# Rebalancing the scan loop: chunk 3 of z moved to GpSimd, ScalarE piece work delayed one step, front pieces moved, ranking and one-hot ops merged

A Trainium2 kernel in raw Bass, reviewed for correctness before it was run.

## The reference

~~~python
import numpy as np
import jax
import jax.numpy as jnp
def _softmax(x, axis=-1):
    return jax.nn.softmax(x, axis=axis)
def _gelu(x):
    return jax.nn.gelu(x, approximate=True)
def _silu(x):
    return jax.nn.silu(x)
def _sigmoid(x):
    return jax.nn.sigmoid(x)
def _layernorm(x, axis=-1, eps=1e-05):
    m = jnp.mean(x, axis=axis, keepdims=True)
    v = jnp.var(x, axis=axis, keepdims=True)
    return (x - m) / jnp.sqrt(v + eps)
def _scatter_add(tgt, idx, src, axis=0):
    return tgt.at[idx].add(src)
def _segment_sum(src, seg, n):
    return jax.ops.segment_sum(src, seg, n)
kernel_name = 'mk_seq_postln_d1_jaxref_r8_4fed11'
def setup_inputs(seed: int=0):
    np.random.seed(seed)
    _w = jnp.asarray
    def _L0_attn_setup():
        import jax, jax.numpy as jnp
        import numpy as np
        B, L, DM = (2, 128, 256)
        DIN, N, DTR, K = (256, 16, 128, 4)
        key = jax.random.key(seed)
        ks = jax.random.split(key, 8)
        s = lambda k, sh: jax.random.normal(k, sh, jnp.float32) * 0.02
        A = jnp.tile(jnp.arange(1, N + 1, dtype=jnp.float32)[None, :], (DIN, 1))
        return {'x': jax.random.normal(ks[0], (B, L, DM), jnp.float32), 'W_in': s(ks[1], (DM, 2 * DIN)), 'conv_w': s(ks[2], (DIN, DIN, K)), 'conv_b': jnp.zeros((DIN,), jnp.float32), 'W_x': s(ks[3], (DIN, DTR + 2 * N)), 'W_dt': s(ks[4], (DTR, DIN)), 'b_dt': jnp.zeros((DIN,), jnp.float32), 'A_log': jnp.log(A), 'D': jnp.ones((DIN,), jnp.float32), 'W_out': s(ks[5], (DIN, DM))}
    _L0_attn_in = _L0_attn_setup()
    def _L0_ffn_setup():
        import jax, jax.numpy as jnp
        import numpy as np
        CAPACITY = 0.125
        HEAD_DIM = 128
        N_HEADS = 16
        N_KV_HEADS = 8
        ROPE_THETA = 10000.0
        EPS = 1e-06
        def _rms_norm(x, w):
            return x * jax.lax.rsqrt(jnp.mean(x * x, axis=-1, keepdims=True) + EPS) * w
        def _rotate_half(t):
            h = t.shape[-1] // 2
            return jnp.concatenate([-t[..., h:], t[..., :h]], axis=-1)
        key = jax.random.key(seed)
        ks = jax.random.split(key, 12)
        B, T, D = (4, 512, 256)
        I = 1024
        s = 0.02
        return {'hidden_states': jax.random.normal(ks[0], (B, T, D), jnp.float32), 'w_router': jax.random.normal(ks[1], (D,), jnp.float32) * s, 'wq': jax.random.normal(ks[2], (D, N_HEADS * HEAD_DIM), jnp.float32) * s, 'bq': jnp.zeros((N_HEADS * HEAD_DIM,), jnp.float32), 'wk': jax.random.normal(ks[3], (D, N_KV_HEADS * HEAD_DIM), jnp.float32) * s, 'bk': jnp.zeros((N_KV_HEADS * HEAD_DIM,), jnp.float32), 'wv': jax.random.normal(ks[4], (D, N_KV_HEADS * HEAD_DIM), jnp.float32) * s, 'bv': jnp.zeros((N_KV_HEADS * HEAD_DIM,), jnp.float32), 'wo': jax.random.normal(ks[5], (N_HEADS * HEAD_DIM, D), jnp.float32) * s, 'w_gate': jax.random.normal(ks[6], (D, I), jnp.float32) * s, 'w_up': jax.random.normal(ks[7], (D, I), jnp.float32) * s, 'w_down': jax.random.normal(ks[8], (I, D), jnp.float32) * s, 'ln1_w': jnp.ones((D,), jnp.float32), 'ln2_w': jnp.ones((D,), jnp.float32)}
    _L0_ffn_in = _L0_ffn_setup()
    _d = {'L0_attn_x': _L0_attn_in['x'], 'L0_attn_W_in': _L0_attn_in['W_in'], 'L0_attn_conv_w': _L0_attn_in['conv_w'], 'L0_attn_conv_b': _L0_attn_in['conv_b'], 'L0_attn_W_x': _L0_attn_in['W_x'], 'L0_attn_W_dt': _L0_attn_in['W_dt'], 'L0_attn_b_dt': _L0_attn_in['b_dt'], 'L0_attn_A_log': _L0_attn_in['A_log'], 'L0_attn_D': _L0_attn_in['D'], 'L0_attn_W_out': _L0_attn_in['W_out'], 'L0_ffn_w_router': _L0_ffn_in['w_router'], 'L0_ffn_wq': _L0_ffn_in['wq'], 'L0_ffn_bq': _L0_ffn_in['bq'], 'L0_ffn_wk': _L0_ffn_in['wk'], 'L0_ffn_bk': _L0_ffn_in['bk'], 'L0_ffn_wv': _L0_ffn_in['wv'], 'L0_ffn_bv': _L0_ffn_in['bv'], 'L0_ffn_wo': _L0_ffn_in['wo'], 'L0_ffn_w_gate': _L0_ffn_in['w_gate'], 'L0_ffn_w_up': _L0_ffn_in['w_up'], 'L0_ffn_w_down': _L0_ffn_in['w_down'], 'L0_ffn_ln1_w': _L0_ffn_in['ln1_w'], 'L0_ffn_ln2_w': _L0_ffn_in['ln2_w']}
    _x0 = _d['L0_attn_x']
    _d['L0_attn_x'] = jax.random.normal(jax.random.fold_in(jax.random.key(seed), 1), (4, 512, 256), dtype=_x0.dtype)
    del _x0
    return _d
def reference(L0_attn_x, L0_attn_W_in, L0_attn_conv_w, L0_attn_conv_b, L0_attn_W_x, L0_attn_W_dt, L0_attn_b_dt, L0_attn_A_log, L0_attn_D, L0_attn_W_out, L0_ffn_w_router, L0_ffn_wq, L0_ffn_bq, L0_ffn_wk, L0_ffn_bk, L0_ffn_wv, L0_ffn_bv, L0_ffn_wo, L0_ffn_w_gate, L0_ffn_w_up, L0_ffn_w_down, L0_ffn_ln1_w, L0_ffn_ln2_w):
    def _L0_attn_ref(x, W_in, conv_w, conv_b, W_x, W_dt, b_dt, A_log, D, W_out):
        import jax, jax.numpy as jnp
        import numpy as np
        B, L, DM = (2, 128, 256)
        DIN, N, DTR, K = (256, 16, 128, 4)
        b, l, _ = x.shape
        n = A_log.shape[1]
        dtr = W_dt.shape[0]
        xz = x @ W_in
        xc, r = jnp.split(xz, 2, axis=-1)
        xt = xc.transpose(0, 2, 1)
        xconv = jax.lax.conv_general_dilated(xt, conv_w, (1,), [(conv_w.shape[2] - 1, 0)], dimension_numbers=('NCH', 'OIH', 'NCH'))
        xs = (xconv + conv_b[None, :, None]).transpose(0, 2, 1)
        u = jax.nn.silu(xs)
        A = -jnp.exp(A_log)
        dbc = u @ W_x
        delta = jax.nn.softplus(dbc[..., :dtr] @ W_dt + b_dt)
        Bm = dbc[..., dtr:dtr + n]
        Cm = dbc[..., dtr + n:]
        deltaA = jnp.exp(jnp.einsum('bld,dn->lbdn', delta, A))
        deltaBu = jnp.einsum('bld,bln->lbdn', delta * u, Bm)
        def step(h, inp):
            dA, dBu, c = inp
            h = dA * h + dBu
            return (h, jnp.einsum('bdn,bn->bd', h, c))
        h0 = jnp.zeros((b, u.shape[-1], n), u.dtype)
        _, ys = jax.lax.scan(step, h0, (deltaA, deltaBu, Cm.transpose(1, 0, 2)))
        y = ys.transpose(1, 0, 2) + u * D
        out = y * jax.nn.silu(r)
        return out @ W_out + xs
    def _L0_ffn_ref(hidden_states, w_router, wq, bq, wk, bk, wv, bv, wo, w_gate, w_up, w_down, ln1_w, ln2_w):
        import jax, jax.numpy as jnp
        import numpy as np
        CAPACITY = 0.125
        HEAD_DIM = 128
        N_HEADS = 16
        N_KV_HEADS = 8
        ROPE_THETA = 10000.0
        EPS = 1e-06
        def _rms_norm(x, w):
            return x * jax.lax.rsqrt(jnp.mean(x * x, axis=-1, keepdims=True) + EPS) * w
        def _rotate_half(t):
            h = t.shape[-1] // 2
            return jnp.concatenate([-t[..., h:], t[..., :h]], axis=-1)
        B, T, D = hidden_states.shape
        k = max(1, int(T * CAPACITY))
        scores = jnp.einsum('btd,d->bt', hidden_states, w_router)
        _, idx = jax.lax.top_k(scores, k)
        idx = jnp.sort(idx, axis=-1)
        b = jnp.arange(B)[:, None]
        sel = hidden_states[b, idx]
        sel_scores = scores[b, idx]
        S = B * k
        x = sel.reshape(S, D)
        pos = idx.reshape(S)
        inv_freq = 1.0 / ROPE_THETA ** (jnp.arange(0, HEAD_DIM, 2, dtype=jnp.float32) / HEAD_DIM)
        ang = pos.astype(jnp.float32)[:, None] * inv_freq
        cos = jnp.concatenate([jnp.cos(ang), jnp.cos(ang)], axis=-1)[:, None, :]
        sin = jnp.concatenate([jnp.sin(ang), jnp.sin(ang)], axis=-1)[:, None, :]
        h = _rms_norm(x, ln1_w)
        q = (h @ wq + bq).reshape(S, N_HEADS, HEAD_DIM)
        kk = (h @ wk + bk).reshape(S, N_KV_HEADS, HEAD_DIM)
        v = (h @ wv + bv).reshape(S, N_KV_HEADS, HEAD_DIM)
        q = q * cos + _rotate_half(q) * sin
        kk = kk * cos + _rotate_half(kk) * sin
        rep = N_HEADS // N_KV_HEADS
        kk = jnp.repeat(kk, rep, axis=1)
        v = jnp.repeat(v, rep, axis=1)
        att = jnp.einsum('shd,thd->hst', q, kk) / np.sqrt(HEAD_DIM)
        causal = jnp.tril(jnp.ones((S, S), bool))
        att = jnp.where(causal[None], att, jnp.finfo(att.dtype).min)
        att = jax.nn.softmax(att, axis=-1)
        attn_out = jnp.einsum('hst,thd->shd', att, v).reshape(S, N_HEADS * HEAD_DIM) @ wo
        x1 = x + attn_out
        h2 = _rms_norm(x1, ln2_w)
        mlp = jax.nn.silu(h2 @ w_gate) * (h2 @ w_up) @ w_down
        processed = x1 + mlp
        gate = jax.nn.sigmoid(sel_scores).reshape(S, 1)
        gated = gate * processed + (1.0 - gate) * x
        output = hidden_states.at[b, idx].set(gated.reshape(B, k, D))
        return output
    x = L0_attn_x
    x = _layernorm(x + _L0_attn_ref(x, L0_attn_W_in, L0_attn_conv_w, L0_attn_conv_b, L0_attn_W_x, L0_attn_W_dt, L0_attn_b_dt, L0_attn_A_log, L0_attn_D, L0_attn_W_out), axis=-1)
    x = _layernorm(x + _L0_ffn_ref(x, L0_ffn_w_router, L0_ffn_wq, L0_ffn_bq, L0_ffn_wk, L0_ffn_bk, L0_ffn_wv, L0_ffn_bv, L0_ffn_wo, L0_ffn_w_gate, L0_ffn_w_up, L0_ffn_w_down, L0_ffn_ln1_w, L0_ffn_ln2_w), axis=-1)
    return x
_drawn_inputs = setup_inputs
def setup_inputs(seed=0):
    import zlib
    import numpy as np
    out = dict(_drawn_inputs(seed))
    spreads = {'L0_attn_conv_b': (0.0, 0.1),
     'L0_attn_b_dt': (0.0, 0.8),
     'L0_attn_D': (1.0, 0.6),
     'L0_ffn_bq': (0.0, 0.8),
     'L0_ffn_bk': (0.0, 0.8),
     'L0_ffn_bv': (0.0, 0.77),
     'L0_ffn_ln1_w': (1.0, 0.6),
     'L0_ffn_ln2_w': (1.0, 0.6)}
    factors = {'L0_attn_W_x': 8.0,
     'L0_attn_W_dt': 33.708,
     'L0_attn_A_log': 8.0,
     'L0_attn_W_out': 8.0,
     'L0_ffn_w_router': 4.34,
     'L0_ffn_wq': 8.0,
     'L0_ffn_wk': 8.0,
     'L0_ffn_wv': 6.99,
     'L0_ffn_wo': 4.197,
     'L0_ffn_w_gate': 8.0,
     'L0_ffn_w_up': 8.0,
     'L0_ffn_w_down': 8.0}
    for name, (base, spread) in spreads.items():
        noise = np.random.default_rng([zlib.crc32(name.encode()), seed]).standard_normal(out[name].shape)
        drawn = base * np.exp(spread * noise) if base else spread * noise
        out[name] = jnp.asarray(drawn.astype(out[name].dtype))
    for name, factor in factors.items():
        out[name] = (out[name] * factor).astype(out[name].dtype)
    return out
~~~

## The kernel before

This version passed the check below.

Parts that the change does not touch are left out, as marked.

~~~python
from contextlib import ExitStack
import numpy as np
import concourse.bass as bass
from concourse import mybir
F32 = mybir.dt.float32
BF16 = mybir.dt.bfloat16
ALU = mybir.AluOpType
ACT = mybir.ActivationFunctionType
AX = mybir.AxisListType
P = 128
HEAD_DIM = 128
N_HEADS = 16
N_KV = 8
CAPACITY = 0.125
ROPE_THETA = 10000.0
LN_EPS = 1e-5
RMS_EPS = 1e-6
ROUND = 1.5 * 2.0**23
TWO_PI = 2.0 * np.pi
LAG_TURN, LAG_MIX = 2, 3
LAG_OUT = (4, 9)
NEG = -1.0e38
FRONT_AT = {
    -24: ("xT0", "xT1"), -23: ("cv0a",), -22: ("cv0b",), -21: ("cv0c",), -20: ("cv0d",), -19: ("cv1a",),
    -18: ("cv1b",), -17: ("cv1c",), -16: ("cv1d",), -13: ("su", "r0", "r1"), -12: ("dt",), -11: ("bc",),
    -10: ("rs", "cr", "dl0", "dl1", "s1"), -9: ("s2",), -8: ("s3",), -7: ("s4",), -6: ("s5", "s6"),
    -4: ("du0", "du1"),
}
FIRST_FRONT = ("xT0", "xT1", "cv0a", "cv0b", "cv0c", "cv0d", "cv1a", "cv1b", "cv1c", "cv1d", "su", "dt", "bc",
               "cr", "dl0", "dl1", "rs", "s1", "r0", "r1", "s3")
EARLY = ("xT0", "xT1", "cv0a", "cv0b", "cv0c", "cv0d", "cv1a")
FIRST_BU = ("cv0c", "cv0d")
TAIL_AT = {
    2: ("y0", "y1", "g0", "g1"), 4: ("o0",), 5: ("o1",), 6: ("ls0", "ls1"), 7: ("lp0", "lp1"),
    8: ("la0", "la1"), 9: ("lx0", "lx1", "ld0", "ld1"), 10: ("sb",), 11: ("k0",), 12: ("k1",), 13: ("k2", "k3"),
    14: ("pf",), 15: ("ga", "cs"),
}
NORM_AT = {5: "hs", 6: "hp", 7: "hr", 8: "ht"}
LAST_TAIL = (
# ... lines 40 to 43 left out
NO_FILL = (
# ... lines 45 to 58 left out
def block_kernel(nc, x, W_in, conv_w, conv_b, W_x, W_dt, b_dt, A_log, D, W_out, w_router, wq, bq, wk, bk, wv, bv,
                 wo, w_gate, w_up, w_down, ln1_w, ln2_w, inv_freq, out):
    B, L, DM = x.shape
    DIN, NST = A_log.shape
    TAPS = conv_w.shape[2]
    DTR = W_dt.shape[0]
    FF = w_gate.shape[1]
    C = L // P
    KD = DM // P
    K = max(1, int(L * CAPACITY))
    S = B * K
    ST = S // P
    PAD = TAPS - 1
    NCOL = DM + 1
    HQK = N_HEADS + N_KV
    FC = FF // P
# ... lines 75 to 102 left out
    NQ = NST // 4
    QP = P // 4
    T_LAST = B * NST - 1
    NU = 2 * B * NST
    def tails(t):
        b, n = t // NST, t % NST
        return [(b - 1, piece) for piece in TAIL_AT.get(n, ())] if b >= 1 else []
    def fronts(t):
        late = {"cv1b": -16, "cv1c": -15, "cv1d": -14}
        return [(b, piece) for b in range(B - 1, 0, -1) for off in sorted(FRONT_AT) for piece in FRONT_AT[off]
                if b * NST + (late.get(piece, off) if b == 1 else off) == t and not (b == 1 and piece in EARLY)]
    def norms(t):
        return NORM_AT.get(t - (B - 1) * NST)
    add_pieces(0, FIRST_FRONT)
# ... lines 117 to 150 left out
    PUTS = B * C // 2 // ST
# ... lines 152 to 160 left out
    with ExitStack() as ctx:
        def sb(name, shape, dt=F32):
            return ctx.enter_context(nc.sbuf_tensor(name, shape, dt))
        def sem(name):
            return ctx.enter_context(nc.semaphore(name))
        bank = [ctx.enter_context(nc.psum_tensor(f"bank{i}", [P, 512], F32)) for i in range(8)]
# ... lines 167 to 214 left out
        NVEC = 5 * KD + N_HEADS + 2 * N_KV
# ... lines 216 to 218 left out
        BQ = 5 * KD
        BV = BQ + HQK
# ... lines 221 to 231 left out
        c_stage = nc.dram_tensor("c_stage", [B, NST, L], F32, kind="Internal").ap()
        b_rows = sb("b_rows", [P, 2, C, NST])
        fold = sb("fold", [P, QP])
        NDA, NBU, NH, NZ, NCW = 4, 4, 4, 2, 2
        KB, NDW = 4 * KD, 12
        BU_BANK, Y_BANK = (0, 2, 3, 1), (4, 5)
        Z_ALL = NZ * 4 * C * DM
# ... lines 239 to 250 left out
        z = sb("z", [P, C, DM])
        compared = z[:].rearrange("p c d -> p (c d)").bitcast(BF16).rearrange("p (c j) -> p c j", c=C)
        stats = sb("stats", [P, C, 6])
        mv = sb("mv", [P, B, C, 2])
        rstd = sb("rstd", [P, B, C])
        shift = sb("shift", [P, B, C])
        x1 = sb("x1", [P, C, NCOL])
        x1_stage = nc.dram_tensor("x1_stage", [B, P, C, DM], F32, kind="Internal").ap()
        junk = sb("junk", [P, 2, L], BF16)
        h_buf = sb("h", [P, ST * DM + KD * S])
        score_diag = sb("score_diag", [P, C, P])
        ranks = sb("ranks", [P, 3, C])
        offset = sb("offset", [P, C])
        chosen = sb("chosen", [P, C])
        place = sb("place", [P, C])
        onehot = sb("onehot", [P, B // 2, C, 2 * K])
        sel = sb("sel", [P, ST, NCOL])
        cosT = sb("cosT", [P, S])
        sinT = sb("sinT", [P, S])
        ss = sb("ss", [P, ST])
        rrms = sb("rrms", [P, ST])
        top = sb("top", [P, N_HEADS, 2])
        bias = sb("bias", [P, N_HEADS, 2])
        sums = sb("sums", [P, N_HEADS, 2])
        rsum = sb("rsum", [P, N_HEADS, 2])
# ... lines 276 to 285 left out
        NQK = 4
# ... lines 287 to 311 left out
        silu_ready = sem("silu_ready")
        res_ready = sem("res_ready")
        sp_exp = sem("sp_exp")
        sp_one = sem("sp_one")
        sp_log = sem("sp_log")
        sp_max = sem("sp_max")
        sp_rest = sem("sp_rest")
        du_ready = sem("du_ready")
        scanned = sem("scanned")
        delta_ready = sem("delta_ready")
        z_act = sem("z_act")
        z_dve = sem("z_dve")
        bu_filled = sem("bu_filled")
        weighed = sem("weighed")
        summed = sem("summed")
        y_taken = sem("y_taken")
        in_delta = [sem(f"in_delta{i}") for i in range(KB)]
        x1_stored = sem("x1_stored")
        x1_loaded = sem("x1_loaded")
        c_staged = sem("c_staged")
        in_c = [sem(f"in_c{i}") for i in range(NCW)]
        decay_made = sem("decay_made")
        g_ready = sem("g_ready")
        var_ready = sem("var_ready")
        rstd_ready = sem("rstd_ready")
# ... lines 337 to 350 left out
        gate_act = sem("gate_act")
        gate_exp = sem("gate_exp")
        m_ready = sem("m_ready")
        change_ready = sem("change_ready")
        out_var = sem("out_var")
        out_rstd = sem("out_rstd")
        shift_ready = sem("shift_ready")
        out_ready = sem("out_ready")
        last_ready = sem("last_ready")
        stored = sem("stored")
        N_CONST = 11
        def z_count(g, c):
            return 4 * (c + 1) if g == 0 else 2 * C + 4 * C * (g - 1) + 4 * (c + 1)
        block = ctx.enter_context(nc.Block())
        @block.sync
        def _(sp):
            def load_x(b):
                if b >= 1:
                    wait_filled(sp, ("xT1", b - 1))
                sp.dma_start(x_rows, x[b].rearrange("(c p) d -> p c d", p=P)).then_inc(in_x[b % 2], 16)
            def load(name, dst, src):
                sp.dma_start(dst, src).then_inc(in_w[name], 16)
            for k in range(KD):
                load(f"conv{k}", conv_raw[:, k, :], conv_w[k * P:(k + 1) * P].rearrange("p i t -> p (i t)"))
            load("w_in", w_in_s, W_in.rearrange("(k p) n -> p k n", p=P))
# ... lines 376 to 388 left out
            def widen_delta(b, h):
                sp.wait_ge(delta_ready, KD * b + h + 1)
                for j in range(4):
                    slot = KB * b + 4 * h + j
                    if slot >= NDW:
                        b0, k0 = (slot - NDW) // KB, (slot - NDW) % KB
                        sp.wait_ge(decay_made, 2 * NST * b0 + KB * (NQ - 1) + k0 + 1)
                    for i in range(4):
                        sp.dma_start(delta_wide[slot % NDW][i * QP:(i + 1) * QP, :],
                                     delta[j * QP:(j + 1) * QP, h, :]).then_inc(in_delta[4 * h + j], 16)
            def store_x1(b):
                sp.wait_ge(rows_ready, 2 * (b + 1))
                sp.dma_start(x1_stage[b], x1[:, :, 0:DM]).then_inc(x1_stored, 16)
            def widen_c(g):
                b, m = g // NQ, g % NQ
                if m == 0:
                    wait_drained(sp, ("bc", b))
                    sp.dma_start(c_stage[b], bcT[NST:, :]).then_inc(c_staged, 16)
                    sp.wait_ge(c_staged, 16 * (b + 1))
# ... lines 408 to 411 left out
                for i in range(4):
                    sp.dma_start(c_wide[g % NCW][i * QP:(i + 1) * QP, :],
                                 c_stage[b, 4 * m + i:4 * m + i + 1, :].partition_broadcast(QP)).then_inc(in_c[g % NCW], 16)
            for g in range(NCW):
                widen_c(g)
            widen_delta(0, 0)
            widen_delta(0, 1)
            load_x(2)
            for g in range(NCW, B * NQ - 2):
                b, m = g // NQ, g % NQ
                widen_c(g)
                if m == 0:
                    widen_delta(b, 1)
                elif m == 2 and b >= 1:
                    store_x1(b - 1)
                elif m == 3:
                    if b == 0:
                        load_x(3)
                    widen_delta(b + 1, 0)
            store_x1(B - 2)
            wait_filled(sp, ("r1", B - 1))
            wait_filled(sp, ("du1", B - 1))
            for k in range(KB):
                sp.wait_ge(in_delta[k], 64 * B)
            sp.wait_ge(sp_max, KD * B)
            sp.wait_ge(du_ready, KD * B)
            sp.wait_ge(res_ready, B)
            load("w_v", w_v, wv.rearrange("(k p) n -> p k n", p=P))
            load("w_o", w_o, wo.rearrange("(h p) n -> p h n", p=P))
            widen_c(B * NQ - 2)
            load("w_dn", w_dn, w_down.rearrange("(f p) n -> p f n", p=P))
            widen_c(B * NQ - 1)
            wait_drained(sp, ("o1", B - 2))
            load("w_qk", w_qk[:, :, 0:N_HEADS * HEAD_DIM], wq.rearrange("(k p) n -> p k n", p=P))
            load("w_qk", w_qk[:, :, N_HEADS * HEAD_DIM:], wk.rearrange("(k p) n -> p k n", p=P))
            sp.wait_ge(scanned, NU)
            sp.wait_ge(weighed, B * NST)
            load("w_gu", w_gu[:, :, 0:FF], w_gate.rearrange("(k p) n -> p k n", p=P))
            load("w_gu", w_gu[:, :, FF:], w_up.rearrange("(k p) n -> p k n", p=P))
            store_x1(B - 1)
            sp.wait_ge(x1_stored, 16 * B)
            sp.dma_start(x1_all, x1_stage.rearrange("b p c d -> p b c d")).then_inc(x1_loaded, 16)
# ... lines 454 to 457 left out
            for i in range(2):
                if i == 1:
                    sp.wait_ge(last_ready, 1)
                rows = out[B - 1, 2 * i * P:2 * (i + 1) * P].rearrange("(c p) d -> p c d", p=P)
                sp.dma_start(rows, out_rows[:, B - 1, 2 * i:2 * i + 2]).then_inc(stored, 16)
            sp.wait_ge(stored, 16 * (B + 1))
        @block.tensor
        def _(pe):
# ... lines 466 to 468 left out
            def convolve(b, o, quarter):
                name = (f"cv{o}", b)
                if quarter == 0:
                    wait_free(pe, name)
                    wait_drained(pe, ("xT0", b))
                    wait_drained(pe, ("xT1", b))
                    pe.wait_ge(conv_pad, 1)
                for j in range(2 * quarter, 2 * quarter + 2):
# ... lines 477 to 481 left out
                if quarter == 3:
                    fill_done(name, mm)
            def front(b, piece):
                o = int(piece[-1]) if piece[-1].isdigit() else 0
                name = (piece, b)
# ... lines 487 to 496 left out
                elif piece in ("r0", "r1"):
                    wait_drained(pe, ("xT0", b))
                    wait_drained(pe, ("xT1", b))
                    for k in range(KD):
                        mm = pe.matmul(t[:], w_in_s[:, k, DIN + o * P:DIN + (o + 1) * P], xT[:, k, PAD:],
# ... lines 502 to 511 left out
                elif piece == "cr":
                    wait_drained(pe, ("bc", b))
                    for c in range(C):
                        mm = pe.transpose(t[:, c * 2 * NST:(c + 1) * 2 * NST], bcT[:, c * P:(c + 1) * P],
# ... lines 516 to 523 left out
                elif piece in ("dl0", "dl1"):
                    pe.wait_ge(in_w["w_dt"], 16)
                    wait_drained(pe, ("dt", b))
                    mm = pe.matmul(t[:], w_dt_s[:, o * P:(o + 1) * P], dtT[:], start=True, stop=True)
                fill_done(name, mm)
            def tail(b, piece):
# ... lines 530 to 548 left out
                elif piece == "sb":
                    for i in range(2):
                        pe.wait_ge(diag_ready, C * b + 2 * (i + 1))
                        mm = pe.matmul(t[:, 2 * P * i:2 * P * (i + 1)], ones[:],
                                       score_diag[:, 2 * i:2 * i + 2, :].rearrange("p c j -> p (c j)"), start=True, stop=True)
                elif piece == "pf":
                    pe.wait_ge(chosen_ready, b + 1)
                    mm = pe.matmul(t[:, 0:C], before[:], chosen[:], start=True, stop=True)
                    for w in range(1, C):
                        mm = pe.matmul(t[:, w:C], ones[:], chosen[:, 0:C - w], start=False, stop=True,
                                       skip_group_check=True)
                elif piece == "ga":
                    pe.wait_ge(onehot_ready, C * (b + 1))
                    r = K * (b % 2)
                    for c in range(C):
                        mm = pe.matmul(t[r:r + K, 0:NCOL], onehot[:, b // 2, c, r:r + K], x1[:, c, :],
                                       start=(c == 0), stop=(c == C - 1))
                elif piece == "cs":
                    pe.wait_ge(tables, 4)
                    for i, tab in enumerate((cos_tab, sin_tab)):
                        for c in range(C):
                            mm = pe.matmul(t[:, i * P:(i + 1) * P], tab[:, c, :], onehot[:, b // 2, c, :],
                                           start=(c == 0), stop=(c == C - 1))
                fill_done(name, mm)
            def turn_bu(u):
                g, k = u // KB, u % KB
                if u >= NBU:
                    pe.wait_ge(scanned, u - NBU + 1)
                for c in range(C):
                    if k == 0:
                        if g == 0 and c >= C // 2:
                            pe.wait_ge(z_dve, 4 * (c - C // 2 + 1))
                        else:
                            pe.wait_ge(z_act, z_count(g, c))
                    mm = turn(bank[BU_BANK[u % NBU]][:, c * P:(c + 1) * P],
                              zed[:, g % NZ, c, k].rearrange("p n d -> p (n d)"))
                mm.then_inc(bu_filled, 1)
            def add_states(w):
                b, m, h = 2 * w // NST, 2 * w % NST // 4, w % 2
                if m == 0 and b >= 1:
                    pe.wait_ge(y_taken, KD * (b - 1) + h + 1)
                pe.wait_ge(weighed, 2 * w + 2)
                for j in range(4):
                    mm = pe.matmul(bank[Y_BANK[h]][j * QP:(j + 1) * QP, :], fold[:],
                                   state[:, (2 * w + j // 2) % NH, j % 2, :], start=(m == 0), stop=(m == NQ - 1),
                                   tile_position=(0, j * QP))
                mm.then_inc(summed, 1)
            def rows_to_T(name, count):
                p = name[1]
                wait_free(pe, name)
# ... lines 599 to 602 left out
            def make_qk(p, j):
                name = ("qk", p, j)
                wait_free(pe, name)
                if j == 0:
                    pe.wait_ge(scanned, NU)
                    pe.wait_ge(in_w["w_qk"], 32)
                    wait_drained(pe, ("h1T", p))
                for i in range(2):
                    head = 2 * j + i
# ... lines 612 to 786 left out
        def _(act):
            seq = [0]
            def link(ins):
                seq[0] += 1
                ins.then_inc(act_seq, 1)
                act.wait_ge(act_seq, seq[0])
            def copy_out(name, dst, src=None, func=ACT.Copy, **kw):
                wait_filled(act, name)
                drain_done(name, act.activation(dst, at(name)[:] if src is None else src, func, **kw))
            def flat(ap):
                return ap.rearrange("p a b -> p (a b)")
            def front(b, piece):
                o = int(piece[-1]) if piece[-1].isdigit() else 0
                name = (piece, b)
# ... lines 801 to 823 left out
                elif piece == "su":
# ... lines 825 to 830 left out
                    elif b == 1:
                        wait_drained(act, ("r1", 0))
                        act.activation(silu_r[0], silu_r[0], ACT.Silu).then_inc(silu_ready, 1)
                elif piece == "dt":
                    copy_out(name, dtT[:])
                elif piece == "bc":
                    if b >= 1:
                        wait_filled(act, ("cr", b - 1))
                        act.wait_ge(c_staged, 16 * b)
                    copy_out(name, bcT[:], at(name)[0:2 * NST, :])
# ... lines 841 to 871 left out
            def rope_tables():
# ... lines 873 to 875 left out
                for tab, f0, sign in ((cos_tab, 0, 1.0), (sin_tab, half, -1.0)):
                    act.activation(tab[:, :, 0:half], ang[:, :, f0:f0 + half], ACT.Sin, scale=sign).then_inc(tables, 1)
                    act.activation(tab[:, :, half:], ang[:, :, f0:f0 + half], ACT.Sin).then_inc(tables, 1)
            def tail(b, piece):
                name = (piece, b)
                if piece in ("o0", "o1"):
                    o = int(piece[-1])
                    if b >= 1:
                        act.wait_ge(x1_ready, 2 * b)
                        act.wait_ge(chosen_ready, b)
                    copy_out(name, flat(z[:, 2 * o:2 * o + 2, :]))
                elif piece in ("la0", "la1"):
                    o = int(piece[-1])
                    act.wait_ge(rstd_ready, 2 * b + o + 1)
                    if b >= 1:
                        wait_filled(act, ("ga", b - 1))
                        act.wait_ge(chosen_ready, b)
                        act.wait_ge(x1_stored, 16 * b)
                    wait_drained(act, (f"o{o}", b))
# ... lines 895 to 902 left out
                elif piece == "cs" and b % 2 == 1:
                    wait_filled(act, name)
                    act.activation(cosT[:, (b // 2) * P:(b // 2 + 1) * P], at(name)[:, 0:P], ACT.Copy)
                    drain_done(name, act.activation(sinT[:, (b // 2) * P:(b // 2 + 1) * P], at(name)[:, P:2 * P], ACT.Copy))
            def make_z(g, c):
                b, m = g // NQ, g % NQ
                if c == 0:
                    for i in range(2):
                        wait_drained(act, (f"du{i}", b))
                    wait_drained(act, ("cr", b))
                    if g >= NZ:
                        act.wait_ge(bu_filled, KB * (g - NZ + 1))
                for i in range(4):
                    n = 4 * m + i
                    act.activation(zed[:, g % NZ, c, :, i, :], du_rows[b % 2][:, c, :].rearrange("p (k d) -> p k d", k=KB), ACT.Copy,
                                   scale=b_rows[:, b % 2, c, n:n + 1]).then_inc(z_act, 1)
            def make_decay(u):
                b, m, k = u // (2 * NST), u // KB % NQ, u % KB
                if m == 0:
# ... lines 922 to 924 left out
                act.activation(decay[:, u % NDA, :], delta_wide[(KB * b + k) % NDW], ACT.Exp,
                               scale=a_neg[:, k, m:m + 1]).then_inc(decay_made, 1)
            def rows_to_T(name, w):
                p = name[1]
                wait_filled(act, name)
# ... lines 930 to 941 left out
                mid = HEAD_DIM // 2
                for i in range(2):
                    w = BQ + 2 * j + i
                    src = at(name)[:, i * P:(i + 1) * P]
                    act.activation(qk_swap[0:mid, i0 % NQK, i, :], src[mid:, :], ACT.Identity, bias=vec[mid:, w:w + 1])
                    last = act.activation(qk_swap[mid:, i0 % NQK, i, :], src[0:mid, :], ACT.Identity,
                                          bias=vec[0:mid, w:w + 1])
                last.then_inc(swapped, 1)
            def copy_v(v):
                if v == 0:
                    wait_filled(act, ("du1", B - 1))
                copy_out(("v", v), v_rows[:, v // 2, (v % 2) * 512:(v % 2 + 1) * 512])
            for v in range(4):
                o, k = v // 2, 2 * (v % 2)
                for t in range(2):
                    name = ("cw", v)
                    wait_filled(act, name)
                    ins = act.activation(conv_t[:, k + t, :, o * P:(o + 1) * P],
                                         at(name)[:, t * KD * P:(t + 1) * KD * P].rearrange("p (i o) -> p i o", i=KD), ACT.Copy)
                drain_done(name, ins)
            copy_out("wT", flat(w_inT))
            copy_out("vec", vec[:], at("vec")[:, 0:NVEC])
            act.wait_ge(in_w["a"], 64)
            link(act.activation(a_exp[:], a_exp[:], ACT.Exp))
            for i in range(4):
                part = slice(i * QP, (i + 1) * QP)
                act.activation(a_neg[part], a_exp[part].rearrange("p k (m n) -> p k m n", n=4)[:, :, :, i], ACT.Copy,
                               scale=-1.0).then_inc(a_ready, 1)
# ... lines 970 to 972 left out
            for piece in FIRST_FRONT:
                if piece == "s3":
                    front(1, "xT0")
                    front(1, "xT1")
                front(0, piece)
            front(0, "du0")
            front(0, "du1")
            make_z(0, 0)
            make_z(0, 1)
            act.wait_ge(a_ready, 4)
            make_decay(0)
            make_decay(1)
            front(1, "cv0d")
            for t in range(B * NST):
                if t // 4 + 1 < B * NQ:
                    for c in ((), (0,), (1, 2), (3,))[t % 4]:
                        make_z(t // 4 + 1, c)
                for u in range(2 * t + 2, min(2 * t + 4, NU)):
                    make_decay(u)
                for b, piece in tails(t):
                    tail(b, piece)
                for b, piece in fronts(t):
                    front(b, piece)
                if norms(t) == "ht":
                    rows_to_T(("h1T", 0), LN1)
            for piece in LAST_TAIL:
                if piece[0] == "q":
                    exchange(0, int(piece[1:]))
                elif piece[0] == "v":
                    copy_v(int(piece[1:]))
                else:
                    tail(B - 1, piece)
            rows_to_T(("h1T", 1), LN1)
            for j in range(HQK // 2):
                exchange(1, j)
            for p in range(ST):
                copy_out(("selT", p), selT[:, p, :])
# ... lines 1010 to 1046 left out
        def _(dve):
# ... lines 1048 to 1052 left out
            def scan(u):
                t, j = u // 2, u % 2
                dve.wait_ge(bu_filled, u + 1)
                dve.wait_ge(decay_made, u + 1)
                if t >= NH and j == 0:
                    dve.wait_ge(summed, (t - NH) // 2 + 1)
                dve.tensor_tensor_scan(state[:, t % NH, j, :], decay[:, u % NDA, :], bank[BU_BANK[u % NBU]][:], 0.0,
                                       ALU.mult, ALU.add).then_inc(scanned, 1)
            def make_z(c):
                for i in range(2):
                    wait_drained(dve, (f"du{i}", 0))
                wait_drained(dve, ("cr", 0))
                for i in range(4):
                    dve.tensor_scalar(zed[:, 0, c, :, i, :], du_rows[0][:, c, :].rearrange("p (k d) -> p k d", k=KB), b_rows[:, 0, c, i:i + 1], None,
                                      ALU.mult).then_inc(z_dve, 1)
            def front(b, piece):
                if piece == "s3" and b == 0:
                    for h in range(KD):
                        w, e, v = sp_w[:, h, :], sp_e[:, h, :], pre[:, h, :]
                        dve.wait_ge(sp_exp, h + 1)
                        dve.tensor_scalar(w, e, 1.0, None, ALU.add).then_inc(sp_one, 1)
                        dve.wait_ge(sp_one, h + 1)
                        link(dve.scalar_tensor_tensor(out=e, in0=w, scalar=-1.0, in1=e, op0=ALU.add, op1=ALU.subtract))
# ... lines 1076 to 1091 left out
                elif piece == "s6" and b == 1:
                    dve.wait_ge(delta_ready, KD * (b + 1))
                    dve.wait_ge(u_ready, b + 1)
                    wait_filled(dve, ("du1", b - 1))
                    dve.tensor_tensor(duT, delta, uT[b % 2], ALU.mult).then_inc(du_ready, KD)
            def tail(b, piece):
# ... lines 1098 to 1116 left out
                elif piece in ("k0", "k1", "k2", "k3"):
# ... lines 1118 to 1123 left out
                    if c:
                        dve.tensor_scalar(compared[:, c, 0:a], at(name)[:, 0:a], score, 0.0, ALU.is_ge, ALU.add,
                                          accum_out=ranks[:, 0, c:c + 1])
                    dve.tensor_scalar(compared[:, c, a:], at(name)[:, a:], score, 0.0, ALU.is_gt, ALU.add,
                                      accum_out=ranks[:, 1, c:c + 1])
                    ins = dve.scalar_tensor_tensor(out=junk[:, 1, a:a + P], in0=at(name)[:, a:a + P], scalar=score,
                                                   in1=earlier[:], op0=ALU.is_equal, op1=ALU.mult,
                                                   accum_out=ranks[:, 2, c:c + 1])
                    if c < C - 1:
                        return
                    drain_done(name, ins)
                    wait_drained(dve, name)
                    link(dve.tensor_tensor(ranks[:, 0, :], ranks[:, 0, :], ranks[:, 1, :], ALU.add))
                    link(dve.tensor_tensor(ranks[:, 2, :], ranks[:, 0, :], ranks[:, 2, :], ALU.add))
                    dve.tensor_scalar(chosen[:], ranks[:, 2, :], float(K), None, ALU.is_lt).then_inc(chosen_ready, 1)
                    dve.wait_ge(chosen_ready, b + 1)
                    link(dve.tensor_scalar(offset[:], chosen[:], -1000.0, 1000.0, ALU.mult, ALU.add))
                    link(dve.memset(ranks[:, 0, 0:1], 0.0))
                elif piece == "pf":
                    wait_filled(dve, name)
                    drain_done(name, dve.tensor_tensor(place[:], at(name)[:, 0:C], offset[:], ALU.add))
                    wait_drained(dve, name)
                    r = K * (b % 2)
                    for c in range(C):
                        dve.tensor_scalar(onehot[:, b // 2, c, r:r + K], slot_no[:], place[:, c:c + 1], None,
                                          ALU.is_equal).then_inc(onehot_ready, 1)
            def layer_norm_stats(rows, first, signal, slot=0):
                chunks = range(first, first + rows.shape[1])
                for c in chunks:
                    ins = dve.bn_stats(stats[:, c, :], rows[:, c - first, :])
                link(ins)
                for c in chunks:
                    ins = dve.bn_aggr(mv[:, slot, c, :], stats[:, c, :])
                ins.then_inc(signal, 1)
            def norm_sum(p):
                for b in (2 * p, 2 * p + 1):
                    wait_drained(dve, ("ga", b))
                dve.tensor_tensor_reduce(h_rows[:, p, :], sel[:, p, 0:DM], sel[:, p, 0:DM], 1.0, 0.0, ALU.mult, ALU.add,
                                         ss[:, p:p + 1]).then_inc(sel_stat, 1)
            def norm_rows(p):
                dve.wait_ge(sel_stat, p + 1)
                dve.wait_ge(sel_rstd, p + 1)
                dve.tensor_scalar(h_rows[:, p, :], sel[:, p, 0:DM], rrms[:, p:p + 1], None, ALU.mult).then_inc(h_ready, 1)
            def rotate(p, j):
                name = ("qk", p, j)
# ... lines 1169 to 1201 left out
            link(dve.tensor_scalar(ang[:, :, 0:half], ang[:, :, 0:half], float(np.pi / 2), None, ALU.add))
            dve.tensor_scalar(ang, ang, -3.1415925, 3.1415925, ALU.max, ALU.min).then_inc(angles, 1)
            for piece in FIRST_FRONT:
                front(0, piece)
# ... lines 1206 to 1228 left out
            for i in range(N_HEADS + LAG_TURN):
                if i < N_HEADS:
# ... lines 1231 to 1233 left out
                    link(dve.tensor_reduce(top[:, h, 1:2], at(("sc", h))[:, P:P + S], AX.X, ALU.max))
                    dve.tensor_scalar(bias[:, h, :], top[:, h, :], -scale, None, ALU.mult).then_inc(top_ready, 1)
                if 1 <= i <= N_HEADS:
                    h = i - 1
# ... lines 1238 to 1245 left out
            for p in range(ST):
# ... lines 1247 to 1249 left out
                dve.wait_ge(h_ready, ST + p)
                wait_filled(dve, ("h1T", p))
                dve.tensor_tensor_reduce(h_rows[:, p, :], x_att[:, p, :], x_att[:, p, :], 1.0, 0.0, ALU.mult, ALU.add,
                                         ss[:, p:p + 1]).then_inc(sel_stat, 1)
# ... lines 1254 to 1258 left out
                dve.wait_ge(sel_rstd, ST + p + 1)
                dve.tensor_scalar(h_rows[:, p, :], x_att[:, p, :], rrms[:, p:p + 1], None, ALU.mult).then_inc(h_ready, 1)
            dve.wait_ge(h_ready, 2 * ST)
            for p in range(ST):
# ... lines 1263 to 1332 left out
        def _(pool):
# ... lines 1334 to 1358 left out
            pool.memset(xT[:, :, 0:PAD], 0.0).then_inc(conv_pad, 1)
            def front(b, piece):
                if piece == "rs":
                    for name in ("xT0", "xT1", "cv0", "cv1"):
# ... lines 1363 to 1376 left out
                elif piece == "s5" and b > 1:
# ... lines 1378 to 1380 left out
                    pool.wait_ge(delta_ready, KD * (b + 1))
                elif piece == "s6" and b > 1:
                    pool.wait_ge(u_ready, b + 1)
                    wait_filled(pool, ("du1", b - 1))
                    pool.tensor_tensor(duT, delta, uT[b % 2], ALU.mult).then_inc(du_ready, KD)
            def weigh(t):
                g = t // 4
                if t % 4 == 0:
                    pool.wait_ge(in_c[g % NCW], 64 * (g // NCW + 1))
                pool.wait_ge(scanned, 2 * t + 2)
                pool.tensor_tensor(state[:, t % NH], state[:, t % NH], c_wide[g % NCW].unsqueeze(1).to_broadcast([P, 2, L]),
                                   ALU.mult).then_inc(weighed, 1)
            def inv_sqrt(dst, var, eps, scale=1.0):
                link(pool.tensor_scalar(dst, var, scale, eps, ALU.mult, ALU.add))
                return pool.tensor_tensor(dst, dst, half_pow[:, 0:dst.shape[1]], ALU.pow)
            def rms(count, halves):
                pool.wait_ge(sel_stat, count)
                inv_sqrt(rrms[:, halves], ss[:, halves], RMS_EPS, 1.0 / DM).then_inc(sel_rstd, 1)
            def add_rotated(p, j):
                name = ("qk", p, j)
                i0 = p * HQK // 2 + j
                wait_drained(pool, name)
                pool.wait_ge(rope_parts, i0 + 1)
                pool.tensor_tensor(qkT[:, 2 * j:2 * j + 2, p * P:(p + 1) * P], qk_raw[:, i0 % NQK], qk_swap[:, i0 % NQK],
                                   ALU.add).then_inc(roped, 1)
            def tail(b, piece):
                if piece in ("g0", "g1"):
                    o = int(piece[-1])
# ... lines 1409 to 1411 left out
                    else:
                        wait_drained(pool, ("r1", b))
                    tokens = slice(o * 2 * P, (o + 1) * 2 * P)
                    pool.tensor_tensor(gT[:, :, tokens], gT[:, :, tokens], silu_r[b % 2][:, :, tokens], ALU.mult).then_inc(g_ready, 1)
# ... lines 1416 to 1427 left out
                    o = int(piece[-1])
                    pool.wait_ge(x1_ready, 2 * b + o + 1)
                    if b >= 1:
                        wait_filled(pool, ("sb", b - 1))
                    for c in range(2 * o, 2 * o + 2):
                        pool.tensor_scalar(score_diag[:, c, :], ident[:], x1[:, c, DM:DM + 1], 1.0,
                                           ALU.mult, ALU.mult).then_inc(diag_ready, 1)
            for piece in FIRST_FRONT:
                front(0, piece)
            for t in range(B * NST):
                if t >= 1:
                    weigh(t - 1)
                for b, piece in tails(t):
                    tail(b, piece)
                for b, piece in fronts(t):
                    front(b, piece)
                if norms(t) == "hp":
                    rms(1, slice(0, 1))
            weigh(T_LAST)
            for piece in LAST_TAIL:
                if piece[0] == "q":
                    add_rotated(0, int(piece[1:]))
                elif piece[0] != "v":
                    tail(B - 1, piece)
            rms(2, slice(1, 2))
            for j in range(HQK // 2):
# ... lines 1454 to 1465 left out
_OUTS = [((4, 512, 256), "float32")]
def kernel(**inputs):
# ... lines 1468 to 1474 left out
    for name in order:
        a = np.ascontiguousarray(inputs[name])
        arrays[f"in_{name}"] = a
        args.append(nc.dram_tensor(f"in_{name}", a.shape, mybir.dt.from_np(a.dtype), kind="ExternalInput").ap())
    freq = (1.0 / ROPE_THETA ** (np.arange(0, HEAD_DIM, 2, dtype=np.float32) / HEAD_DIM)).astype(np.float32)
    arrays["in_inv_freq"] = freq
    args.append(nc.dram_tensor("in_inv_freq", freq.shape, F32, kind="ExternalInput").ap())
    shape, dtype = _OUTS[0]
    args.append(nc.dram_tensor("out_0", shape, mybir.dt.from_np(np.dtype(dtype)), kind="ExternalOutput").ap())
# ... lines 1484 to 1487 left out
~~~

## The change

The change takes load off ScalarE and VectorE during the 64-step scan. GpSimd now builds chunk 3 of every z group from group 1 on, counted by a new semaphore `z_pool`. ScalarE drains the pieces of step t-1 between the two decays of step t, so it waits less on TensorE, and `xT`, `bc` and `du` move one step earlier to keep their lead. VectorE sums the three rank parts with one reduce and writes each batch's one-hot block with one compare, and one `widen_c` is issued earlier on the DMA queue.

~~~diff
--- before.py
+++ after.py
@@ -20,12 +20,12 @@
 LAG_TURN, LAG_MIX = 2, 3
 LAG_OUT = (4, 9)
 NEG = -1.0e38
 FRONT_AT = {
-    -24: ("xT0", "xT1"), -23: ("cv0a",), -22: ("cv0b",), -21: ("cv0c",), -20: ("cv0d",), -19: ("cv1a",),
-    -18: ("cv1b",), -17: ("cv1c",), -16: ("cv1d",), -13: ("su", "r0", "r1"), -12: ("dt",), -11: ("bc",),
+    -25: ("xT0", "xT1"), -23: ("cv0a",), -22: ("cv0b",), -21: ("cv0c",), -20: ("cv0d",), -19: ("cv1a",),
+    -18: ("cv1b",), -17: ("cv1c",), -16: ("cv1d",), -13: ("su", "r0", "r1"), -12: ("dt", "bc"),
     -10: ("rs", "cr", "dl0", "dl1", "s1"), -9: ("s2",), -8: ("s3",), -7: ("s4",), -6: ("s5", "s6"),
-    -4: ("du0", "du1"),
+    -5: ("du0", "du1"),
 }
 FIRST_FRONT = ("xT0", "xT1", "cv0a", "cv0b", "cv0c", "cv0d", "cv1a", "cv1b", "cv1c", "cv1d", "su", "dt", "bc",
                "cr", "dl0", "dl1", "rs", "s1", "r0", "r1", "s3")
 EARLY = ("xT0", "xT1", "cv0a", "cv0b", "cv0c", "cv0d", "cv1a")
@@ -259,8 +259,9 @@
         junk = sb("junk", [P, 2, L], BF16)
         h_buf = sb("h", [P, ST * DM + KD * S])
         score_diag = sb("score_diag", [P, C, P])
         ranks = sb("ranks", [P, 3, C])
+        rank_sum = sb("rank_sum", [P, C])
         offset = sb("offset", [P, C])
         chosen = sb("chosen", [P, C])
         place = sb("place", [P, C])
         onehot = sb("onehot", [P, B // 2, C, 2 * K])
@@ -320,8 +321,9 @@
         scanned = sem("scanned")
         delta_ready = sem("delta_ready")
         z_act = sem("z_act")
         z_dve = sem("z_dve")
+        z_pool = sem("z_pool")
         bu_filled = sem("bu_filled")
         weighed = sem("weighed")
         summed = sem("summed")
         y_taken = sem("y_taken")
@@ -359,9 +361,9 @@
         last_ready = sem("last_ready")
         stored = sem("stored")
         N_CONST = 11
         def z_count(g, c):
-            return 4 * (c + 1) if g == 0 else 2 * C + 4 * C * (g - 1) + 4 * (c + 1)
+            return 4 * (c + 1) if g == 0 else 2 * C + 4 * (C - 1) * (g - 1) + 4 * (c + 1)
         block = ctx.enter_context(nc.Block())
         @block.sync
         def _(sp):
             def load_x(b):
@@ -427,8 +429,9 @@
                 elif m == 3:
                     if b == 0:
                         load_x(3)
                     widen_delta(b + 1, 0)
+            widen_c(B * NQ - 2)
             store_x1(B - 2)
             wait_filled(sp, ("r1", B - 1))
             wait_filled(sp, ("du1", B - 1))
             for k in range(KB):
@@ -437,9 +440,8 @@
             sp.wait_ge(du_ready, KD * B)
             sp.wait_ge(res_ready, B)
             load("w_v", w_v, wv.rearrange("(k p) n -> p k n", p=P))
             load("w_o", w_o, wo.rearrange("(h p) n -> p h n", p=P))
-            widen_c(B * NQ - 2)
             load("w_dn", w_dn, w_down.rearrange("(f p) n -> p f n", p=P))
             widen_c(B * NQ - 1)
             wait_drained(sp, ("o1", B - 2))
             load("w_qk", w_qk[:, :, 0:N_HEADS * HEAD_DIM], wq.rearrange("(k p) n -> p k n", p=P))
@@ -557,9 +559,9 @@
                     for w in range(1, C):
                         mm = pe.matmul(t[:, w:C], ones[:], chosen[:, 0:C - w], start=False, stop=True,
                                        skip_group_check=True)
                 elif piece == "ga":
-                    pe.wait_ge(onehot_ready, C * (b + 1))
+                    pe.wait_ge(onehot_ready, b + 1)
                     r = K * (b % 2)
                     for c in range(C):
                         mm = pe.matmul(t[r:r + K, 0:NCOL], onehot[:, b // 2, c, r:r + K], x1[:, c, :],
                                        start=(c == 0), stop=(c == C - 1))
@@ -577,8 +579,10 @@
                 for c in range(C):
                     if k == 0:
                         if g == 0 and c >= C // 2:
                             pe.wait_ge(z_dve, 4 * (c - C // 2 + 1))
+                        elif c == C - 1:
+                            pe.wait_ge(z_pool, g)
                         else:
                             pe.wait_ge(z_act, z_count(g, c))
                     mm = turn(bank[BU_BANK[u % NBU]][:, c * P:(c + 1) * P],
                               zed[:, g % NZ, c, k].rearrange("p n d -> p (n d)"))
@@ -950,8 +954,15 @@
             def copy_v(v):
                 if v == 0:
                     wait_filled(act, ("du1", B - 1))
                 copy_out(("v", v), v_rows[:, v // 2, (v % 2) * 512:(v % 2 + 1) * 512])
+            def drain(t):
+                for b, piece in tails(t):
+                    tail(b, piece)
+                for b, piece in fronts(t):
+                    front(b, piece)
+                if norms(t) == "ht":
+                    rows_to_T(("h1T", 0), LN1)
             for v in range(4):
                 o, k = v // 2, 2 * (v % 2)
                 for t in range(2):
                     name = ("cw", v)
@@ -983,19 +994,16 @@
             make_decay(0)
             make_decay(1)
             front(1, "cv0d")
             for t in range(B * NST):
-                if t // 4 + 1 < B * NQ:
-                    for c in ((), (0,), (1, 2), (3,))[t % 4]:
-                        make_z(t // 4 + 1, c)
-                for u in range(2 * t + 2, min(2 * t + 4, NU)):
-                    make_decay(u)
-                for b, piece in tails(t):
-                    tail(b, piece)
-                for b, piece in fronts(t):
-                    front(b, piece)
-                if norms(t) == "ht":
-                    rows_to_T(("h1T", 0), LN1)
+                if 2 * t + 2 < NU:
+                    make_decay(2 * t + 2)
+                drain(t - 1)
+                if 2 * t + 3 < NU:
+                    make_decay(2 * t + 3)
+                if t // 4 + 1 < B * NQ and t % 4 < C - 1:
+                    make_z(t // 4 + 1, t % 4)
+            drain(T_LAST)
             for piece in LAST_TAIL:
                 if piece[0] == "q":
                     exchange(0, int(piece[1:]))
                 elif piece[0] == "v":
@@ -1132,22 +1140,20 @@
                     if c < C - 1:
                         return
                     drain_done(name, ins)
                     wait_drained(dve, name)
-                    link(dve.tensor_tensor(ranks[:, 0, :], ranks[:, 0, :], ranks[:, 1, :], ALU.add))
-                    link(dve.tensor_tensor(ranks[:, 2, :], ranks[:, 0, :], ranks[:, 2, :], ALU.add))
-                    dve.tensor_scalar(chosen[:], ranks[:, 2, :], float(K), None, ALU.is_lt).then_inc(chosen_ready, 1)
+                    link(dve.tensor_reduce(rank_sum[:], ranks[:].rearrange("p a c -> p c a"), AX.X, ALU.add))
+                    dve.tensor_scalar(chosen[:], rank_sum[:], float(K), None, ALU.is_lt).then_inc(chosen_ready, 1)
                     dve.wait_ge(chosen_ready, b + 1)
                     link(dve.tensor_scalar(offset[:], chosen[:], -1000.0, 1000.0, ALU.mult, ALU.add))
-                    link(dve.memset(ranks[:, 0, 0:1], 0.0))
                 elif piece == "pf":
                     wait_filled(dve, name)
                     drain_done(name, dve.tensor_tensor(place[:], at(name)[:, 0:C], offset[:], ALU.add))
                     wait_drained(dve, name)
                     r = K * (b % 2)
-                    for c in range(C):
-                        dve.tensor_scalar(onehot[:, b // 2, c, r:r + K], slot_no[:], place[:, c:c + 1], None,
-                                          ALU.is_equal).then_inc(onehot_ready, 1)
+                    shape = [P, C, K]
+                    dve.tensor_tensor(onehot[:, b // 2, :, r:r + K], slot_no[:].unsqueeze(1).to_broadcast(shape),
+                                      place[:].unsqueeze(2).to_broadcast(shape), ALU.is_equal).then_inc(onehot_ready, 1)
             def layer_norm_stats(rows, first, signal, slot=0):
                 chunks = range(first, first + rows.shape[1])
                 for c in chunks:
                     ins = dve.bn_stats(stats[:, c, :], rows[:, c - first, :])
@@ -1389,8 +1395,18 @@
                     pool.wait_ge(in_c[g % NCW], 64 * (g // NCW + 1))
                 pool.wait_ge(scanned, 2 * t + 2)
                 pool.tensor_tensor(state[:, t % NH], state[:, t % NH], c_wide[g % NCW].unsqueeze(1).to_broadcast([P, 2, L]),
                                    ALU.mult).then_inc(weighed, 1)
+            def make_z(g):
+                b, m, c = g // NQ, g % NQ, C - 1
+                wait_drained(pool, ("du1", b))
+                wait_drained(pool, ("cr", b))
+                if g >= NZ:
+                    pool.wait_ge(bu_filled, KB * (g - NZ + 1))
+                shape = [P, KB, 4, QP]
+                rows = du_rows[b % 2][:, c, :].rearrange("p (k d) -> p k d", k=KB).unsqueeze(2).to_broadcast(shape)
+                cols = b_rows[:, b % 2, c, 4 * m:4 * m + 4].unsqueeze(1).unsqueeze(3).to_broadcast(shape)
+                pool.tensor_tensor(zed[:, g % NZ, c], rows, cols, ALU.mult).then_inc(z_pool, 1)
             def inv_sqrt(dst, var, eps, scale=1.0):
                 link(pool.tensor_scalar(dst, var, scale, eps, ALU.mult, ALU.add))
                 return pool.tensor_tensor(dst, dst, half_pow[:, 0:dst.shape[1]], ALU.pow)
             def rms(count, halves):
@@ -1436,8 +1452,10 @@
                 front(0, piece)
             for t in range(B * NST):
                 if t >= 1:
                     weigh(t - 1)
+                if t % 4 == 1 and t // 4 + 1 < B * NQ:
+                    make_z(t // 4 + 1)
                 for b, piece in tails(t):
                     tail(b, piece)
                 for b, piece in fronts(t):
                     front(b, piece)
~~~

## The check

The check is the build for the chip, then a run in the instruction-level simulator with its race detector on. The run must end, and the outputs must be finite and agree with the reference within bounds. The ways it can end:

A. it passes
B. a data race: two accesses to the same memory (SBUF, PSUM or DRAM) that nothing orders, a PSUM bank conflict among them
C. a semaphore race: a wait that different increments can meet, or an increment or clear that is not ordered with a wait and can change what the wait sees
D. deadlock or hang: instructions wait on each other for ever, whether the build finds the cycle, the simulator stops, or the run times out
E. NaN or inf turns up in an output or on the way
F. wrong values: finite, but they differ from the reference by more than the check allows
G. a read of memory that was never written or still holds another tile's data, or an access out of bounds
H. the build refuses the kernel: no space, an operand or instruction that the hardware rules do not allow, or a check of the builder such as low-precision accumulation
I. the chip stops the program with an error

## The review, before the run

**z counts.** ScalarE makes chunks 0 and 1 of group 0 (8 increments), then three chunks of 4 per group. `2 * C + 4 * (C - 1) * (g - 1) + 4 * (c + 1)` gives 12 for g=1, c=0, which matches. `z_pool` rises by 1 per group from g=1, and TensorE waits for `g`. Group 0's chunks 2 and 3 still wait on `z_dve`. Safe.

**z buffers.** GpSimd waits `bu_filled >= KB * (g - NZ + 1)` before reusing a slot. Its reads of `du_rows` and `b_rows` precede the rewrite two batches later, because TensorE waits on `z_pool` before it fills the later `cr` and `du`. Operands are [128, 8, 4, 32], three free dimensions. GpSimd waits only for `du1`. That suffices if `du1` holds chunks 2 and 3, or if one engine drains both in order; the drain code is not shown.

**Ranks.** `ranks[:, 0, 0]` is no longer overwritten, so an initial zero survives and the memset can go. The reduce over "p c a" sums the same three terms. `rank_sum` is guarded by `link` and `chosen_ready`. Safe.

**One-hot.** Shapes are [128, 4, 64] throughout. One increment per batch matches `onehot_ready, b + 1`. Safe in the visible code.

**DMA queue.** `widen_c(14)` should wait only for weighing up to about step 52 and is needed at step 57. Safe.

**ScalarE order.** `drain(-1)` is empty. `du` at -5 is drained in ScalarE iteration 16b-4, just before `make_z(4b, 0)` needs it. Leaving it at -4 would have blocked ScalarE on itself.

**PSUM banks: least trust.** PSUM has eight banks. `BU_BANK` holds 0 to 3 and `Y_BANK` holds 4 and 5 throughout the scan. Two banks are left for all other pieces. Around step 27:

- `cv0` of batch 3 opens at 48-23 = 25. It accumulates over four steps and calls `fill_done` only in quarter 3, at step 28.
- `sb` of batch 0 is filled at step 26 (n=10). VectorE reads it in place, and `if c < C - 1: return` delays its drain to `k3` at step 29.
- `du0` and `du1` of batch 2 now fall at 32-5 = 27. Before, they came at 28, behind `cv0d`, because `fronts` lists the higher batch first.

At step 27 both spare banks are therefore taken. If `du0` is given the convolution's bank, TensorE waits for a drain that needs `cv0d`, which stands later in its own stream. That can never clear.

If `du0` is given `sb`'s bank, TensorE stops until VectorE reaches `k3` at step 29. The turn lead appears to be u = 2t+2 and 2t+3: the old ScalarE loop finished group g's z at step 4g-1, exactly when u = 8g is due. TensorE would then have issued turns only up to u=57. `scan(58)` waits `bu_filled >= 59`, and turn 58 lies behind the blocked `du0`. ScalarE is also stuck in `drain(27)` on `du0`, so decay 59 is not made.

VectorE escapes only if it runs the tails of step 29 before `scan(58)`. Its loop is not shown, but scan first is likelier. Step 11 has a milder form: `cv0` of batch 2 is open, so `du0` and `du1` must share the other bank. Alternating them would also block.

The bank assignment is in code that is not shown and that the change does not edit. No assignment to two banks gives `du0` a free bank at step 27.

**Other risks.** A hidden wait that still uses the old `onehot_ready` or `z_act` totals would hang. A `du` drain split over two engines by feature half would make the `du1`-only wait a race.

Chances: A 30%, B 6%, C 1%, D 54%, E 1%, F 3%, G 1%, H 3%, I 1%.

Forecast: D.

## The result

The version deadlocked.

~~~text
DeadlockException: Deadlock detected!
simulate(): machine quiescent with 8 timeline(s) still parked — deadlock:
  core 0 I-1106: parked on SemWait { wait: SyncWait { sync_type: semaphore, id: 115, ant_name: Some("drained7"), wait_mode: sem_ge_imm, wait_value: Some(25), wait_reg: None }, receive_overhead_ns: 12 }
  core 0 I-244: parked on SemWait { wait: SyncWait { sync_type: semaphore, id: 172, ant_name: Some("decay_made"), wait_mode: sem_ge_imm, wait_value: Some(60), wait_reg: None }, receive_overhead_ns: 0 }
  core 0 I-2914: parked on SemWait { wait: SyncWait { sync_type: semaphore, id: 107, ant_name: Some("filled7"), wait_mode: sem_ge_imm, wait_value: Some(26), wait_reg: None }, receive_overhead_ns: 8 }
  core 0 I-2916: parked on DeviceAcquire { device: Engine { engine: Activation, component: WAIT_STAGE }, role: OTHER, parts: DeviceParts { mask: 65535, mode: 0 } }
  core 0 I-2918: parked on DeviceAcquire { device: Engine { engine: Activation, component: WAIT_STAGE }, role: OTHER, parts: DeviceParts { mask: 65535, mode: 0 } }
  core 0 I-2921: parked on DeviceAcquire { device: Engine { engine: Activation, component: WAIT_STAGE }, role: OTHER, parts: DeviceParts { mask: 65535, mode: 0 } }
  core 0 I-3989: parked on SemWait { wait: SyncWait { sync_type: semaphore, id: 155, ant_name: Some("bu_filled"), wait_mode: sem_ge_imm, wait_value: Some(59), wait_reg: None }, receive_overhead_ns: 11 }
  core 0 I-5114: parked on SemWait { wait: SyncWait { sync_type: semaphore, id: 115, ant_name: Some("drained7"), wait_mode: sem_ge_imm, wait_value: Some(27), wait_reg: None }, receive_overhead_ns: 8 }
  Core 0: PE waits for ACT, ACT waits for PE.
  Core 0: PE is stuck at I-1106 (EventSemaphore, just before kernel.py:469): drained7 (Sem115) is 24 and must be >= 25. ACT I-2914 (Activation, kernel.py:799) would add 1, but ACT is stuck at it; 22 more instructions would add to it.
  Core 0: ACT is stuck at I-2914 (Activation, kernel.py:799): filled7 (Sem107) is 25 and must be >= 26. PE I-1110 (Matmult, kernel.py:469) would add 1, but comes 4 instructions after I-1106, where PE is stuck; 21 more instructions would add to it.
  Core 0: DVE is stuck at I-3989 (EventSemaphore, just before kernel.py:1067): bu_filled (Sem155) is 58 and must be >= 59. PE I-1121 (Matmult, kernel.py:469) would add 1, but comes 13 instructions after I-1106, where PE is stuck; 69 more instructions would add to it.
[cut]
~~~

## The repair

A later version passed the same check. Against the failing version:

~~~diff
--- before.py
+++ after.py
@@ -25,21 +25,21 @@
     -18: ("cv1b",), -17: ("cv1c",), -16: ("cv1d",), -13: ("su", "r0", "r1"), -12: ("dt", "bc"),
     -10: ("rs", "cr", "dl0", "dl1", "s1"), -9: ("s2",), -8: ("s3",), -7: ("s4",), -6: ("s5", "s6"),
     -5: ("du0", "du1"),
 }
 FIRST_FRONT = ("xT0", "xT1", "cv0a", "cv0b", "cv0c", "cv0d", "cv1a", "cv1b", "cv1c", "cv1d", "su", "dt", "bc",
                "cr", "dl0", "dl1", "rs", "s1", "r0", "r1", "s3")
 EARLY = ("xT0", "xT1", "cv0a", "cv0b", "cv0c", "cv0d", "cv1a")
 FIRST_BU = ("cv0c", "cv0d")
 TAIL_AT = {
-    2: ("y0", "y1", "g0", "g1"), 4: ("o0",), 5: ("o1",), 6: ("ls0", "ls1"), 7: ("lp0", "lp1"),
-    8: ("la0", "la1"), 9: ("lx0", "lx1", "ld0", "ld1"), 10: ("sb",), 11: ("k0",), 12: ("k1",), 13: ("k2", "k3"),
-    14: ("pf",), 15: ("ga", "cs"),
+    1: ("y0", "y1", "g0", "g1"), 3: ("o0",), 4: ("o1",), 5: ("ls0", "ls1"), 6: ("lp0", "lp1"),
+    7: ("la0", "la1"), 8: ("lx0", "lx1", "ld0", "ld1"), 9: ("sb", "k0", "k1"), 10: ("k2", "k3"),
+    13: ("pf",), 15: ("ga", "cs"),
 }
 NORM_AT = {5: "hs", 6: "hp", 7: "hr", 8: "ht"}
 LAST_TAIL = (
     "y0", "y1", "g0", "g1", "q0", "q1", "o0", "q2", "ls0", "q3", "lp0", "ls1", "q4", "o1", "lp1", "q5", "q6",
     "la0", "la1", "lx0", "lx1", "ld0", "ld1", "q7", "q8", "sb", "k0", "k1", "k2", "k3", "v0", "q9", "q10", "pf",
     "q11", "ga", "v1", "cs",
 )
 NO_FILL = (
     "su", "s1", "s2", "s3", "s4", "s5", "s6", "rs", "y0", "y1", "g0", "g1", "ls0", "ls1",
~~~

## Why

**The fault.** The front table moves the two `du` pieces one step earlier, `-5: ("du0", "du1")`. The tail table keeps `10: ("sb",), 11: ("k0",), 12: ("k1",), 13: ("k2", "k3")`. With NST = 16 the two now overlap on the two PSUM banks that `BU_BANK, Y_BANK = (0, 2, 3, 1), (4, 5)` leave for the pieces.

- `cv0` of batch 3 runs over steps 25 to 28 and signals its fill only in quarter 3.
- `sb` of batch 0 is filled at step 26. VectorE reads it in place, and because of `if c < C - 1: return` it is released only by `k3`, at step 29.
- `du0` of batch 2 is due at step 27, when both banks are held.

**Code order.** In TensorE's stream, `sb` comes first, then `cv0c` of batch 3, then `du0`, `du1`, and then turn 58. In VectorE's stream, `scan(58)`, the first scan of step 29, comes before `k3` of that step. So TensorE waits at `du0` for VectorE's later `k3`. VectorE waits at `scan(58)` for TensorE's later turn 58.

**The message.** `filled7` is 25 and `drained7` is 24, so the 25th item of bank 7 is filled but not released. An unfinished convolution would not have counted as filled, so that item fits `sb`. TensorE needs `drained7` at 25 before it fills item 26. VectorE has run scans 0 to 57 and needs `bu_filled` at 59, and it is 58.

ScalarE I-2914 sits, by line count, in `copy_out` and waits for item 26. That fits `du0` in `drain(27)`, run in trip t = 28. The listing's `PE waits for ACT, ACT waits for PE` names one pending instruction that would raise `drained7`. That instruction belongs to the next item and cannot come first. The increment that is really missing is among the `22 more`.

The other waiters follow.

- The wait for `decay_made` 60 is `widen_delta(2, 1)` at j = 3 (slot 23; 32 + 24 + 3 + 1 = 60). It needs decay 59, which comes right after `drain(27)`.
- The wait for `drained7` 27 fits GpSimd's `make_z(8)` at step 29, which needs `du1` as item 27.

**Earlier version.** With `du` at -4, it came at step 28, behind turns 58 and 59, so VectorE could run `scan(58)` and `scan(59)` and reach `k3`.

**The repair.** The only change is in `TAIL_AT`. The lines `9: ("sb", "k0", "k1"), 10: ("k2", "k3")` remove the fault. `sb` of batch 0 is now filled at step 25 and released at step 26, behind scans whose turns precede `du0`. The bank is free at step 27. This cures the cycle; it does not quiet the check.

The one-step shift of `y0` to `ld1` gives `sb` its inputs early enough for step 9. `pf` at 13 is not needed to break this cycle. Putting `du` back to -4 alone would probably not do (not run). `make_z(8, 0)` runs at t = 28 and waits for `du1`, while ScalarE would drain `du1` only in trip 29.

The merged rank sum, the one-hot compare, `z_count`, `z_pool` and the moved `widen_c` have no part in it. The new ScalarE order is not needed for the cycle between TensorE and VectorE either.

**Not settled.** The bank assignment and the step loops of TensorE and VectorE are not printed. That item 25 is `sb`, and that scan precedes `k3` within a step, is inferred from the counts and from the repair that passed.

## On a chip

Yes, it would hang there too: the cycle lies in semaphore waits and in program order, not in a checker's rule. The Trainium skill's page "Debugging Trainium Hangs" names an unsatisfiable set of semaphore waits as a cause of hangs, and its TensorE page says matmuls keep program order, so turn 58 cannot overtake `du0`. No chip run is shown.

## The review in hindsight

The review was right, in letter and in cause. The deciding step was to lay the pieces on a step axis against the two spare banks: "At step 27 both spare banks are therefore taken." It then followed the case "If `du0` is given `sb`'s bank" to turns up to 57, `scan(58)` waiting for 59, and decay 59 not made. The tool shows `bu_filled` at 58 with 59 wanted, and a waiter for the 60th decay.

It left two branches open, the convolution's bank and `sb`'s bank. `filled7` at 25 above `drained7` at 24 picks the second. For the order in VectorE's loop it said only that scan first was likelier, which the parked scan bears out.

The weighting was cautious. It stated that no assignment to two banks gives `du0` a free one, and gave D 54%. Part of the remaining doubt was whether VectorE reaches `k3` before `scan(58)`, and the review had marked that as unseen.

## What to carry to other kernels

When a schedule table moves a piece even one step, list for every spare PSUM bank the step that fills it and the step that releases it, over all batches that overlap. An operand read in place holds its bank until its last reader, and an accumulation spread over steps holds its bank until its last part is in and the result has been drained. If the release stands behind work in the reader's stream that needs a later instruction of the blocked engine, the kernel deadlocks. In the listing, check whether the instruction named for an increment belongs to the item being waited for; it may belong to the next one.
